# DLRM forward pass: embedding lookups, pairwise dot products, three-layer top network

A Trainium2 kernel in raw Bass, and a series of changes to it. Each change is traced through the code, then its result is given.

The kernel handles 512 samples as four tiles of 128. Eight embedding fields are looked up as one-hot matmuls over a high and a low part of each table, and eighteen are gathered by indirect DMA, transposed into `turn_ps` and moved into `vecs` by the scalar engine. For each sample a small matmul writes all slot products into `gram_ps`; the vector engine transposes them into `zfull`, the scalar and vector engines pick the pairs, and the tensor engine transposes these through `zt_ps` for the first dense layer. The last tile splits its `gram` in two, so that the products of the first 22 slots go ahead of the last two groups. Every engine runs its own queue, and counted semaphores order all sharing of PSUM banks, among them `y_ps` in the bank of `zt_ps` and half of the second layer in `h1_ps[0]`.

## The inputs

The reference program's inputs, by name, type and shape:

~~~text
r_dense_features: float32 [512, 128]
ids: int32 [512, 26]
tbl_0: float32 [125000, 128]
tbl_1: float32 [12500, 128]
tbl_2: float32 [1000, 128]
tbl_3: float32 [12500, 128]
tbl_4: float32 [1000, 128]
tbl_5: float32 [1250, 128]
tbl_6: float32 [1000, 128]
tbl_7: float32 [12500, 128]
tbl_8: float32 [1250, 128]
tbl_9: float32 [1250, 128]
tbl_10: float32 [12500, 128]
tbl_11: float32 [1250, 128]
tbl_12: float32 [1250, 128]
tbl_13: float32 [1000, 128]
tbl_14: float32 [1000, 128]
tbl_15: float32 [1250, 128]
tbl_16: float32 [1250, 128]
tbl_17: float32 [1000, 128]
tbl_18: float32 [1000, 128]
tbl_19: float32 [12500, 128]
tbl_20: float32 [1250, 128]
tbl_21: float32 [12500, 128]
tbl_22: float32 [12500, 128]
tbl_23: float32 [1000, 128]
tbl_24: float32 [1000, 128]
tbl_25: float32 [1250, 128]
W_top1: float32 [607, 512]
b_top1: float32 [512]
W_top2: float32 [512, 256]
b_top2: float32 [256]
W_top3: float32 [256, 1]
~~~

## The kernel

This version passes the check below.

~~~python
from contextlib import ExitStack
import numpy as np
import concourse.bass as bass
from concourse import mybir
F32 = mybir.dt.float32
F32R = mybir.dt.float32r
I32 = mybir.dt.int32
ALU = mybir.AluOpType
ACT = mybir.ActivationFunctionType
P = 128
BATCH, DIM, FIELDS = 512, 128, 26
TILES = BATCH // P
SLOTS = FIELDS + 1
H1, H2 = 512, 256
ONEHOT = [2, 4, 6, 13, 14, 17, 18, 23]
GATHERED = [f for f in range(FIELDS) if f not in ONEHOT]
NOH = len(ONEHOT)
FIXED = 1 + NOH
OH_ROWS = 1000
OH_PART = 125
OH_CH = OH_ROWS // OH_PART
DVE_CH = [OH_CH - 1 - j % 2 for j in range(NOH)]
GROUP = [4, 3, 3, 3, 3, 2]
GROUPS = len(GROUP)
GROUP_AT = [sum(GROUP[:i]) for i in range(GROUPS + 1)]
LATE_GROUPS = 2
EARLY_GROUPS = GROUPS - LATE_GROUPS
EARLY = FIXED + GROUP_AT[EARLY_GROUPS]
LATE = SLOTS - EARLY
HALF = EARLY // 2
LATE_HALF = (LATE - 1) // 2
ZCH = 3
ZK = HALF * HALF
ZB = HALF * (HALF - 1)
ZL = LATE * EARLY
ZC = ZL + LATE * LATE_HALF
assert GROUP_AT[-1] == len(GATHERED) and GROUPS % 2 == 0 and GROUPS == NOH - 2
assert EARLY % 2 == 0 and LATE % 2 == 1 and ZC <= ZK <= P
Z_WRAP = EARLY
Z_LATE = Z_WRAP + HALF - 1
Z_LATE_WRAP = Z_LATE + LATE
Z_ROWS = Z_LATE_WRAP + LATE_HALF
Z_STEPS = 4
ETS = SLOTS + 1
BLK = 32
QUADS = P // BLK
NT1, NT2 = H1 // P, H2 // P
def slot_fields():
    return [0] + [1 + f for f in ONEHOT] + [1 + f for f in GATHERED]
def w1_pair_rows():
    chunks = [
        [(f, f + step) for f in range(HALF) for step in range(1, HALF + 1)],
        [(f, (f + step) % EARLY) for f in range(HALF, EARLY) for step in range(1, HALF)],
        [(EARLY + k, f) for k in range(LATE) for f in range(EARLY)]
        + [(EARLY + k, EARLY + (k + step) % LATE) for k in range(LATE) for step in range(1, LATE_HALF + 1)],
    ]
    of = slot_fields()
    rows = []
    for chunk in chunks:
        rows.append([])
        for f, g in chunk:
            a, b = sorted((of[f], of[g]))
            if a == 0:
                rows[-1].append(DIM + b - 1)
            else:
                i, j = a - 1, b - 1
                rows[-1].append(DIM + FIELDS + i * FIELDS - i * (i + 1) // 2 + j - i - 1)
    return rows
def dlrm_tower(nc, ids, ids_oh, dense_t, oh_tables, tables, w1_pairs, w1_dense, w2, w3, b1, b2, ident, rows, out):
    ctx = ExitStack()
    with ctx:
        def sb(name, shape, dt=F32):
            return ctx.enter_context(nc.sbuf_tensor(name, shape, dt))
        def psum(name, shape):
            return ctx.enter_context(nc.psum_tensor(name, shape, F32))
        def sem(name):
            return ctx.enter_context(nc.semaphore(name))
        ids_sb = sb("ids_sb", [P, TILES * FIELDS], I32)
        ids_bc = sb("ids_bc", [OH_PART, NOH, BATCH], I32)
        ident_sb = sb("ident_sb", [P, P])
        rows_sb = sb("rows_sb", [OH_PART, 2 * OH_CH + 1])
        raw = sb("raw", [OH_PART, 2, OH_CH * DIM])
        hi = sb("hi", [OH_PART, 2, OH_CH, DIM], F32R)
        lo = sb("lo", [OH_PART, 2, OH_CH, DIM], F32R)
        onehot = sb("onehot", [OH_PART, 2, OH_CH, BATCH], F32R)
        dist = sb("dist", [OH_PART, BATCH])
        fixed = sb("fixed", [P, FIXED, BATCH])
        got = sb("got", [P, len(GATHERED), DIM])
        vecs = sb("vecs", [P, P, ETS])
        zfull = sb("zfull", [P, Z_ROWS, BLK])
        pairs = sb("pairs", [P, ZCH, ZK])
        zt = sb("zt", [ZK, ZCH, P])
        w1p_sb = sb("w1p_sb", [ZK, ZCH, H1])
        w1d_sb = sb("w1d_sb", [P, 2, H1])
        w1s_sb = sb("w1s_sb", [P, H1])
        w2_sb = sb("w2_sb", [P, NT1, H2])
        w3_sb = sb("w3_sb", [P, NT2])
        b1_sb = sb("b1_sb", [P, NT1])
        b2_sb = sb("b2_sb", [P, NT2])
        h1 = sb("h1", [P, NT1, P])
        h2 = sb("h2", [P, NT2, BATCH])
        y_sb = sb("y_sb", [P, TILES])
        turn_ps = [psum(f"turn_ps{i}", [P, 512]) for i in range(2)]
        gram_ps = psum("gram_ps", [P, BLK, BLK])
        zt_ps = psum("zt_ps", [P, 512])
        h1_ps = [psum(f"h1_ps{i}", [P, 512]) for i in range(2)]
        h2_ps = psum("h2_ps", [P, 512])
        h2_at = [h2_ps[:, 0:P], h1_ps[0][:, 0:P]]
        y_ps = zt_ps[:, ZCH * P:ZCH * P + TILES]
        ids_in = sem("ids_in")
        rows_in = sem("rows_in")
        bc_in = [sem(f"bc_in{j}") for j in range(NOH)]
        table_in = [sem(f"table_in{i}") for i in range(2)]
        ident_in = sem("ident_in")
        dense_in = sem("dense_in")
        weights_in = sem("weights_in")
        gathered = [sem(f"gathered{i}") for i in range(GROUPS)]
        hi_ready = sem("hi_ready")
        lo_ready = sem("lo_ready")
        oh_dve = sem("oh_dve")
        dist_ready = sem("dist_ready")
        oh_act = sem("oh_act")
        looked_up = sem("looked_up")
        fixed_ready = sem("fixed_ready")
        turned = sem("turned")
        vecs_fixed = sem("vecs_fixed")
        vecs_moved = sem("vecs_moved")
        gram_cleared = sem("gram_cleared")
        gram_done = sem("gram_done")
        z_ready = sem("z_ready")
        pairs_padded = sem("pairs_padded")
        pairs_act = sem("pairs_act")
        pairs_dve = sem("pairs_dve")
        zt_done = sem("zt_done")
        zt_ready = sem("zt_ready")
        w1_summed = sem("w1_summed")
        h1_done = sem("h1_done")
        h1a_ready = sem("h1a_ready")
        h1b_ready = sem("h1b_ready")
        h2_done = sem("h2_done")
        h2_ready = sem("h2_ready")
        h2_far_ready = sem("h2_far_ready")
        y_done = sem("y_done")
        y_ready = sem("y_ready")
        out_done = sem("out_done")
        def walk(row, slot, count, steps):
            z = zfull[:]
            return bass.AP(z.tensor, z.offset + BLK * row + slot, [z.ap[0], [BLK + 1, count], [BLK, steps]])
        chunk0 = pairs[:, 0, :].rearrange("b (f s) -> b f s", s=HALF), walk(1, 0, HALF, HALF)
        chunk1 = pairs[:, 1, 0:ZB].rearrange("b (f s) -> b f s", s=HALF - 1), walk(HALF + 1, HALF, HALF, HALF - 1)
        late_early = pairs[:, 2, 0:ZL].rearrange("b (k f) -> b k f", f=EARLY), zfull[:, Z_LATE:Z_LATE + LATE, 0:EARLY]
        late_late = pairs[:, 2, ZL:ZC].rearrange("b (k s) -> b k s", s=LATE_HALF), walk(Z_LATE + 1, EARLY, LATE, LATE_HALF)
        block = ctx.enter_context(nc.Block())
        @block.sync
        def _(sp):
            sp.dma_start(ids_sb[:], ids).then_inc(ids_in, 16)
            for j in range(NOH):
                if j >= 2:
                    sp.wait_ge(lo_ready, j - 1)
                sp.dma_start(ids_bc[:, j, :], ids_oh[j:j + 1, :].to_broadcast([OH_PART, BATCH])).then_inc(bc_in[j], 16)
                if j >= 1:
                    sp.dma_start(raw[:, j % 2, :], oh_tables[j]).then_inc(table_in[j % 2], 16)
                if j == 1:
                    sp.dma_start(ident_sb[:], ident).then_inc(ident_in, 16)
            sp.dma_start(fixed[:, 0, :], dense_t).then_inc(dense_in, 16)
            for there, here in ((w1p_sb, w1_pairs), (w1d_sb, w1_dense), (w2_sb, w2), (w3_sb, w3), (b1_sb, b1), (b2_sb, b2)):
                sp.dma_start(there[:], here).then_inc(weights_in, 16)
            sp.wait_ge(y_ready, 1)
            sp.dma_start(out, y_sb[:]).then_inc(out_done, 16)
            sp.wait_ge(out_done, 16)
        @block.gpsimd
        def _(pool):
            pool.wait_ge(ids_in, 16)
            for t in range(TILES):
                for i in range(GROUPS):
                    if t > 0:
                        pool.wait_ge(turned, GROUPS * (t - 1) + i + 1)
                    for k in range(GROUP_AT[i], GROUP_AT[i + 1]):
                        at = t * FIELDS + GATHERED[k]
                        nc.gpsimd.indirect_dma_start(
                            out=got[:, k, :], out_offset=None, in_=tables[k],
                            in_offset=bass.IndirectOffsetOnAxis(ap=ids_sb[:, at:at + 1], axis=0),
                        ).then_inc(gathered[i], 16)
        @block.scalar
        def _(act):
            act.dma_start(rows_sb[:], rows).then_inc(rows_in, 16)
            act.dma_start(raw[:, 0, :], oh_tables[0]).then_inc(table_in[0], 16)
            def look_up(j):
                if j < NOH:
                    act.wait_ge(table_in[j % 2], 16 * (j // 2 + 1))
                    if j >= 2:
                        act.wait_ge(looked_up, j - 1)
                    nc.scalar.activation(hi[:, j % 2].rearrange("p c d -> p (c d)"), raw[:, j % 2, :],
                                         ACT.Copy).then_inc(hi_ready, 1)
                    act.wait_ge(bc_in[j], 16)
                    act.wait_ge(rows_in, 16)
                    for c in range(DVE_CH[j], OH_CH):
                        n = sum(OH_CH - m for m in DVE_CH[:j]) + c - DVE_CH[j]
                        if n > 0:
                            act.wait_ge(oh_act, n)
                        nc.scalar.activation(dist[:], ids_bc[:, j, :], ACT.Square,
                                             bias=rows_sb[:, OH_CH + c:OH_CH + c + 1]).then_inc(dist_ready, 1)
                        act.wait_ge(dist_ready, n + 1)
                        nc.scalar.activation(onehot[:, j % 2, c, :], dist[:], ACT.Relu,
                                             bias=rows_sb[:, 2 * OH_CH:], scale=-1.0).then_inc(oh_act, 1)
                if j >= 1:
                    act.wait_ge(looked_up, j)
                    nc.scalar.activation(fixed[:, j, :], h1_ps[(j - 1) % 2][:, 0:BATCH],
                                         ACT.Copy).then_inc(fixed_ready, 1)
            def move_group(t, i):
                act.wait_ge(turned, GROUPS * t + i + 1)
                nc.scalar.activation(
                    vecs[:, :, FIXED + GROUP_AT[i]:FIXED + GROUP_AT[i + 1]].rearrange("d b s -> d s b"),
                    turn_ps[i % 2][:, 0:GROUP[i] * P].rearrange("d (s b) -> d s b", s=GROUP[i]),
                    ACT.Copy).then_inc(vecs_moved, 1)
            def move_fixed(t):
                nc.scalar.activation(vecs[:, :, 0:FIXED].rearrange("d b s -> d s b"),
                                     fixed[:, :, bass.ds(t * P, P)], ACT.Copy).then_inc(vecs_fixed, 1)
            def relu_h1a(t):
                act.wait_ge(h1_done, 2 * t + 1)
                for n in range(NT1 // 2):
                    nc.scalar.activation(h1[:, n, :], h1_ps[0][:, n * P:(n + 1) * P], ACT.Relu,
                                         bias=b1_sb[:, n:n + 1]).then_inc(h1a_ready, 1)
            def relu_h2(t):
                act.wait_ge(h2_done, NT2 * t + 1)
                nc.scalar.activation(h2[:, 0, bass.ds(t * P, P)], h2_at[0], ACT.Relu, bias=b2_sb[:, 0:1]).then_inc(h2_ready, 1)
            def early_pairs(t):
                act.wait_ge(z_ready, Z_STEPS * t + 1)
                nc.scalar.activation(*chunk0, ACT.Copy).then_inc(pairs_act, 1)
            def late_pairs(t):
                act.wait_ge(z_ready, Z_STEPS * t + 3)
                nc.scalar.activation(*late_early, ACT.Copy).then_inc(pairs_act, 1)
            for j in range(NOH):
                look_up(j)
                if j >= 2:
                    move_group(0, j - 2)
            act.wait_ge(fixed_ready, NOH - 1)
            act.wait_ge(dense_in, 16)
            nc.scalar.activation(vecs[:, :, 0:NOH].rearrange("d b s -> d s b"), fixed[:, 0:NOH, 0:P],
                                 ACT.Copy).then_inc(vecs_fixed, 1)
            act.wait_ge(looked_up, NOH)
            last_sum = h1_ps[(NOH - 1) % 2]
            nc.scalar.activation(vecs[:, :, NOH], last_sum[:, 0:P], ACT.Copy).then_inc(vecs_fixed, 1)
            nc.scalar.activation(fixed[:, NOH, :], last_sum[:, 0:BATCH], ACT.Copy).then_inc(fixed_ready, 1)
            act.wait_ge(weights_in, 6 * 16)
            act.wait_ge(fixed_ready, NOH)
            with act.Fori(1, TILES - 1) as t:
                act.wait_ge(gram_done, t)
                move_group(t, 0)
                move_group(t, 1)
                early_pairs(t - 1)
                late_pairs(t - 1)
                move_fixed(t)
                for i in range(2, GROUPS - 1):
                    move_group(t, i)
                relu_h1a(t - 1)
                move_group(t, GROUPS - 1)
                relu_h2(t - 1)
            act.wait_ge(gram_done, TILES - 1)
            move_group(TILES - 1, 0)
            move_group(TILES - 1, 1)
            early_pairs(TILES - 2)
            late_pairs(TILES - 2)
            move_fixed(TILES - 1)
            for i in range(2, EARLY_GROUPS):
                move_group(TILES - 1, i)
            relu_h1a(TILES - 2)
            for i in range(EARLY_GROUPS, GROUPS):
                move_group(TILES - 1, i)
            early_pairs(TILES - 1)
            relu_h2(TILES - 2)
            late_pairs(TILES - 1)
            relu_h1a(TILES - 1)
            relu_h2(TILES - 1)
            act.wait_ge(y_done, 1)
            nc.scalar.activation(y_sb[:], y_ps, ACT.Copy).then_inc(y_ready, 1)
        @block.vector
        def _(dve):
            nc.vector.memset(gram_ps[:], 0.0).then_inc(gram_cleared, 1)
            nc.vector.memset(pairs[:, 1, ZB:], 0.0).then_inc(pairs_padded, 1)
            nc.vector.memset(pairs[:, 2, ZC:], 0.0).then_inc(pairs_padded, 1)
            for j in range(NOH):
                dve.wait_ge(bc_in[j], 16)
                dve.wait_ge(rows_in, 16)
                if j >= 2:
                    dve.wait_ge(looked_up, j - 1)
                for c in range(DVE_CH[j]):
                    nc.vector.tensor_scalar(onehot[:, j % 2, c, :], ids_bc[:, j, :], rows_sb[:, c:c + 1], None,
                                            ALU.is_equal).then_inc(oh_dve, 1)
                    if c == 3:
                        dve.wait_ge(hi_ready, j + 1)
                        nc.vector.tensor_tensor(lo[:, j % 2].rearrange("p c d -> p (c d)"), raw[:, j % 2, :],
                                                hi[:, j % 2].rearrange("p c d -> p (c d)"),
                                                ALU.subtract).then_inc(lo_ready, 1)
            dve.wait_ge(weights_in, 6 * 16)
            nc.vector.tensor_tensor(w1s_sb[:], w1d_sb[:, 0, :], w1d_sb[:, 1, :], ALU.add).then_inc(w1_summed, 1)
            def turn_gram(rows, g0, g1):
                nc.vector.transpose(zfull[:, rows:rows + g1 - g0, :], gram_ps[:, :, g0:g1].rearrange("q b g -> q g b")
                                    ).then_inc(z_ready, 1)
            def early_products(t):
                dve.wait_ge(gram_done, t + 1)
                if not (isinstance(t, int) and t == 0):
                    dve.wait_ge(pairs_act, 2 * t)
                    dve.wait_ge(pairs_dve, 2 * t)
                    dve.wait_ge(zt_done, 2 * t)
                turn_gram(0, 0, EARLY)
                turn_gram(Z_WRAP, 0, HALF - 1)
            def late_products(t):
                if isinstance(t, int) and t == TILES - 1:
                    dve.wait_ge(gram_done, TILES + 1)
                turn_gram(Z_LATE, EARLY, SLOTS)
                turn_gram(Z_LATE_WRAP, EARLY, EARLY + LATE_HALF)
            def early_pairs(t):
                dve.wait_ge(z_ready, Z_STEPS * t + 2)
                nc.vector.tensor_copy(*chunk1).then_inc(pairs_dve, 1)
            def late_pairs(t):
                dve.wait_ge(z_ready, Z_STEPS * t + 4)
                nc.vector.tensor_copy(*late_late).then_inc(pairs_dve, 1)
            def zt_copy(t):
                dve.wait_ge(zt_done, 2 * t + 2)
                if not (isinstance(t, int) and t == 0):
                    dve.wait_ge(h1_done, 2 * t)
                nc.vector.tensor_copy(zt[:].rearrange("k c b -> k (c b)"), zt_ps[0:ZK, 0:ZCH * P]
                                      ).then_inc(zt_ready, 1)
            def relu_h1b(t):
                dve.wait_ge(h1_done, 2 * t + 2)
                if not (isinstance(t, int) and t == 0):
                    dve.wait_ge(h2_done, NT2 * t)
                for n in range(NT1 // 2, NT1):
                    m = n - NT1 // 2
                    nc.vector.tensor_scalar(h1[:, n, :], h1_ps[1][:, m * P:(m + 1) * P], b1_sb[:, n:n + 1], 0.0,
                                            ALU.add, ALU.max).then_inc(h1b_ready, 1)
            def relu_h2_far(t):
                dve.wait_ge(h2_done, NT2 * t + 2)
                nc.vector.tensor_scalar(h2[:, 1, bass.ds(t * P, P)], h2_at[1], b2_sb[:, 1:2], 0.0, ALU.add, ALU.max
                                        ).then_inc(h2_far_ready, 1)
            early_products(0)
            late_products(0)
            early_pairs(0)
            late_pairs(0)
            zt_copy(0)
            relu_h1b(0)
            with dve.Fori(1, TILES - 1) as t:
                early_products(t)
                late_products(t)
                early_pairs(t)
                late_pairs(t)
                relu_h2_far(t - 1)
                zt_copy(t)
                relu_h1b(t)
            early_products(TILES - 1)
            early_pairs(TILES - 1)
            relu_h2_far(TILES - 2)
            dve.wait_ge(zt_done, 2 * TILES - 1)
            dve.wait_ge(h1_done, 2 * (TILES - 1))
            nc.vector.tensor_copy(zt[:, 0:2, :].rearrange("k c b -> k (c b)"), zt_ps[0:ZK, 0:2 * P]).then_inc(zt_ready, 1)
            late_products(TILES - 1)
            late_pairs(TILES - 1)
            dve.wait_ge(zt_done, 2 * TILES)
            nc.vector.tensor_copy(zt[:, 2, :], zt_ps[0:ZK, 2 * P:3 * P]).then_inc(zt_ready, 1)
            relu_h1b(TILES - 1)
            relu_h2_far(TILES - 1)
        @block.tensor
        def _(pe):
            def look_up(j):
                if j >= 2:
                    pe.wait_ge(fixed_ready, j - 1)
                for c in range(OH_CH):
                    if c < DVE_CH[j]:
                        pe.wait_ge(oh_dve, sum(DVE_CH[:j]) + c + 1)
                    else:
                        pe.wait_ge(oh_act, sum(OH_CH - m for m in DVE_CH[:j]) + c - DVE_CH[j] + 1)
                    if c == 0:
                        pe.wait_ge(hi_ready, j + 1)
                    nc.tensor.matmul(h1_ps[j % 2][:, 0:BATCH], hi[:, j % 2, c, :], onehot[:, j % 2, c, :],
                                     start=(c == 0), stop=False)
                pe.wait_ge(lo_ready, j + 1)
                for c in range(OH_CH):
                    last = nc.tensor.matmul(h1_ps[j % 2][:, 0:BATCH], lo[:, j % 2, c, :], onehot[:, j % 2, c, :],
                                            start=False, stop=(c == OH_CH - 1))
                last.then_inc(looked_up, 1)
            def turn_group(t, i):
                pe.wait_ge(gathered[i], 16 * GROUP[i] * t + 16 * GROUP[i])
                if not (isinstance(t, int) and t == 0 and i < 2):
                    pe.wait_ge(vecs_moved, GROUPS * t + i - 1)
                for k in range(GROUP[i]):
                    last = nc.tensor.transpose(turn_ps[i % 2][:, k * P:(k + 1) * P], got[:, GROUP_AT[i] + k, :],
                                               ident_sb[:])
                last.then_inc(turned, 1)
            def gram(slots, columns):
                for b in range(BLK):
                    for j in range(QUADS):
                        last = nc.tensor.matmul(gram_ps[BLK * j:BLK * j + slots, b, columns[0]:columns[1]],
                                                vecs[:, BLK * j + b, 0:slots],
                                                vecs[:, BLK * j + b, columns[0]:columns[1]], start=True, stop=True)
                last.then_inc(gram_done, 1)
            def whole_gram(t):
                pe.wait_ge(vecs_fixed, t + 2)
                pe.wait_ge(vecs_moved, GROUPS * t + GROUPS)
                if not (isinstance(t, int) and t == 0):
                    pe.wait_ge(z_ready, Z_STEPS * t)
                gram(SLOTS, (0, SLOTS))
            def turn_pairs(t, chunks):
                for c in chunks:
                    pe.wait_ge(pairs_act if c == 0 else pairs_dve, 2 * t + 1 if c < 2 else 2 * t + 2)
                    if c == 2:
                        pe.wait_ge(pairs_act, 2 * t + 2)
                    last = nc.tensor.transpose(zt_ps[0:ZK, c * P:(c + 1) * P], pairs[:, c, :], ident_sb[:])
                    if c > 0:
                        last.then_inc(zt_done, 1)
            def layer1_dense(t):
                for n in range(NT1):
                    bank, col = h1_ps[n // 2], (n % 2) * P
                    nc.tensor.matmul(bank[:, col:col + P], w1s_sb[:, n * P:(n + 1) * P],
                                     fixed[:, 0, bass.ds(t * P, P)], start=(n % 2 == 0), stop=False,
                                     skip_group_check=True)
            def layer1_pairs(t, parts, chunks):
                pe.wait_ge(zt_ready, t + 2 if isinstance(t, int) and t == TILES - 1 and 2 in chunks else t + 1)
                for n in parts:
                    bank, col = h1_ps[n // 2], (n % 2) * P
                    for c in chunks:
                        last = nc.tensor.matmul(bank[:, col:col + P], w1p_sb[:, c, n * P:(n + 1) * P], zt[:, c, :],
                                                start=False, stop=(c == ZCH - 1), skip_group_check=True)
                    if n % 2 == 1 and 2 in chunks:
                        last.then_inc(h1_done, 1)
            def layer2(t):
                for m in range(NT2):
                    for n in range(NT1):
                        if m == 0:
                            half = NT1 // 2
                            pe.wait_ge(h1a_ready if n < half else h1b_ready, half * t + n % half + 1)
                        last = nc.tensor.matmul(h2_at[m], w2_sb[:, n, m * P:(m + 1) * P],
                                                h1[:, n, :], start=(n == 0), stop=(n == NT1 - 1))
                    last.then_inc(h2_done, 1)
            def banks_free(t):
                pe.wait_ge(h2_ready, t + 1)
                pe.wait_ge(h2_far_ready, t + 1)
            def layer3(t):
                pe.wait_ge(h2_ready, t + 1)
                pe.wait_ge(h2_far_ready, t + 1)
                for m in range(NT2):
                    last = nc.tensor.matmul(y_ps[:, t:t + 1], h2[:, m, t * P:(t + 1) * P], w3_sb[:, m:m + 1],
                                            start=(m == 0), stop=(m == NT2 - 1))
                if t == TILES - 1:
                    last.then_inc(y_done, 1)
            early = {1: [(0, 0)], 2: [(0, 1)], 3: [(0, 2)], 4: [(0, 3)], 5: [(0, 4)], 6: [(0, 5), (1, 0)], 7: [(1, 1)]}
            for j in range(NOH):
                look_up(j)
                if j == 0:
                    pe.wait_ge(ident_in, 16)
                for t, i in early.get(j, []):
                    turn_group(t, i)
            pe.wait_ge(gram_cleared, 1)
            pe.wait_ge(pairs_padded, 2)
            whole_gram(0)
            pe.wait_ge(weights_in, 6 * 16)
            pe.wait_ge(w1_summed, 1)
            pe.wait_ge(fixed_ready, NOH)
            with pe.Fori(1, TILES - 1) as t:
                turn_group(t, 2)
                turn_pairs(t - 1, range(ZCH))
                turn_group(t, 3)
                layer1_dense(t - 1)
                turn_group(t, 4)
                layer1_pairs(t - 1, range(NT1 - 1), range(ZCH))
                turn_group(t, 5)
                layer1_pairs(t - 1, [NT1 - 1], range(ZCH))
                whole_gram(t)
                layer2(t - 1)
                turn_group(t + 1, 0)
                turn_group(t + 1, 1)
                banks_free(t - 1)
            last_tile = TILES - 1
            turn_group(last_tile, 2)
            turn_pairs(last_tile - 1, range(ZCH))
            layer1_dense(last_tile - 1)
            layer1_pairs(last_tile - 1, range(NT1 - 1), range(ZCH))
            turn_group(last_tile, 3)
            layer1_pairs(last_tile - 1, [NT1 - 1], range(ZCH))
            pe.wait_ge(vecs_fixed, last_tile + 2)
            pe.wait_ge(vecs_moved, GROUPS * last_tile + EARLY_GROUPS)
            pe.wait_ge(z_ready, Z_STEPS * last_tile)
            gram(EARLY, (0, EARLY))
            turn_group(last_tile, 4)
            turn_group(last_tile, 5)
            layer2(last_tile - 1)
            pe.wait_ge(vecs_moved, GROUPS * TILES)
            pe.wait_ge(z_ready, Z_STEPS * last_tile + 2)
            gram(SLOTS, (0, SLOTS))
            turn_pairs(last_tile, [0, 1])
            banks_free(last_tile - 1)
            layer1_dense(last_tile)
            layer1_pairs(last_tile, range(NT1), [0, 1])
            turn_pairs(last_tile, [2])
            layer1_pairs(last_tile, range(NT1), [2])
            for t in range(TILES - 2):
                layer3(t)
            layer2(TILES - 1)
            layer3(TILES - 2)
            layer3(TILES - 1)
def kernel(**inputs):
    import concourse.bacc as bacc
    from concourse.bass_utils import run_bass_kernel_spmd
    a = {k: np.asarray(v) for k, v in inputs.items()}
    ids = a["ids"]
    w1 = a["W_top1"]
    row_of = (OH_CH * np.arange(OH_PART)[:, None] + np.arange(OH_CH)[None, :]).astype(np.float32)
    rows = np.concatenate([row_of, -row_of, np.ones((OH_PART, 1), np.float32)], axis=1)
    w1_pairs = np.zeros((ZK, ZCH, H1), w1.dtype)
    for c, chunk in enumerate(w1_pair_rows()):
        w1_pairs[:len(chunk), c, :] = w1[chunk]
    arrays = {
        "ids": ids.reshape(P, TILES * FIELDS),
        "ids_oh": np.stack([ids[:, f].reshape(P, TILES).T.reshape(BATCH) for f in ONEHOT]),
        "dense_t": a["r_dense_features"].reshape(P, TILES, DIM).transpose(2, 1, 0).reshape(DIM, BATCH),
        "oh_tables": np.stack([a[f"tbl_{f}"].reshape(OH_PART, OH_CH * DIM) for f in ONEHOT]),
        "w1_pairs": w1_pairs,
        "w1_dense": np.stack([w1[:DIM], w1[-DIM:]], axis=1),
        "w2": a["W_top2"].reshape(NT1, P, H2).transpose(1, 0, 2),
        "w3": a["W_top3"].reshape(NT2, P).T,
        "b1": a["b_top1"].reshape(NT1, P).T,
        "b2": a["b_top2"].reshape(NT2, P).T,
        "ident": np.eye(P, dtype=np.float32),
        "rows": rows,
    }
    for f in GATHERED:
        arrays[f"tbl_{f}"] = a[f"tbl_{f}"]
    arrays = {k: np.ascontiguousarray(v) for k, v in arrays.items()}
    nc = bacc.Bacc("TRN2", target_bir_lowering=False, num_devices=1)
    d = {k: nc.dram_tensor(k, v.shape, mybir.dt.from_np(v.dtype), kind="ExternalInput").ap()
         for k, v in arrays.items()}
    y = nc.dram_tensor("y", (BATCH, 1), F32, kind="ExternalOutput").ap()
    dlrm_tower(nc, d["ids"], d["ids_oh"], d["dense_t"], [d["oh_tables"][j] for j in range(NOH)],
               [d[f"tbl_{f}"] for f in GATHERED], d["w1_pairs"], d["w1_dense"], d["w2"], d["w3"],
               d["b1"], d["b2"], d["ident"], d["rows"], y.rearrange("(p t) o -> p (t o)", t=TILES))
    r = run_bass_kernel_spmd(nc, [arrays], core_ids=[0])
    return r.results[0]["y"]
~~~

## The check

Each version is built for the chip and then run in the instruction-level simulator with its race detector on. The run must end, and the outputs must be finite and agree with the reference within bounds. A version can fail by a data race (a PSUM bank conflict among them), a semaphore race, a deadlock, NaN or inf, wrong values, a read of memory that it has not written, or a refusal by the build. The simulator fills memory that was never written with NaN and refuses most reads of bytes that still belong to an earlier tile.

## Change 1, to the kernel above

~~~diff
--- before.py
+++ after.py
@@ -485,8 +485,7 @@
             turn_group(last_tile, 5)
             layer2(last_tile - 1)
             pe.wait_ge(vecs_moved, GROUPS * TILES)
-            pe.wait_ge(z_ready, Z_STEPS * last_tile + 2)
-            gram(SLOTS, (0, SLOTS))
+            gram(SLOTS, (EARLY, SLOTS))
             turn_pairs(last_tile, [0, 1])
             banks_free(last_tile - 1)
             layer1_dense(last_tile)
~~~

The last tile's second `gram` call computes only columns `EARLY` to `SLOTS`, and the `z_ready` wait in front of it is removed. Two things are to be checked: whether the second `gram` cannot write a `gram_ps` bank while `early_products(TILES - 1)` is reading it, and whether columns `EARLY` to `SLOTS` hold everything that `late_products(TILES - 1)` turns into values used later.

`early_products(TILES - 1)` starts at `gram_done` 4, which `gram(EARLY, (0, EARLY))` gives. It issues `turn_gram(0, 0, EARLY)` and `turn_gram(Z_WRAP, 0, HALF - 1)`, which read both 2 KiB banks of `gram_ps` and raise `z_ready` to 13 and 14.

On the tensor engine the last remaining `z_ready` wait is for 12, before the first `gram`. `layer2(last_tile - 1)` waits for `h1b_ready` 6, from a `relu_h1b` that the vector engine issues before these reads. `vecs_moved` 24 comes from the scalar engine, whose largest `z_ready` wait up to there is 11. No wait covers 13 or 14, so the second `gram` can write while the `Z_WRAP` transpose still reads. Columns 22 to 26 and 0 to 9 are disjoint, but the Trainium skill's page "PSUM — Partial Sum Buffer" has two engines collide on one bank and quadrant whatever the bytes.

`late_products(TILES - 1)` reads only columns 22 to 26, which this `gram` writes for all 27 slots, so the values suffice. The unordered bank access is a data race.

Verdict: it fails with a data race.

Result: the version failed with a data race.

~~~text
PsumBankConflict: PSUM bank conflict (core 0): PE WRITE(gram_ps) and the earlier DVE READ(gram_ps) both use PSUM bank 2, partitions 0-31, and nothing orders them: the earlier instruction is DVE instruction #95 and engine PE is only synchronized with DVE instructions through #93. Two engines may not access one 2048-byte PSUM bank within the same 32-partition quadrant at the same time, reads included and whether or not their bytes overlap (here partitions 0-127 on DVE and 0-26 on PE): the bank is one single-ported RAM per partition and the hardware does not arbitrate. On trn2 the NEFF runs to completion and NRT reports TRAINIUM_NC_ERROR_TYPE_PSUM_COLLISION (NRT_EXEC_COMPLETED_WITH_ERR, code 1004), a colliding read can return corrupted data and a colliding Activation or DVE write is mostly dropped; measured for every pairing of a PE write, an Activation read or write and a DVE read or write in one block, clean across quadrants and across banks. Order the two with a semaphore wait, or put them on different banks. (neuron-cc's scheduler fences such pairs, in a pass concourse does not run; Tile serializes the accesses to each PSUM bank.)
[cut]
~~~

## Change 2, to the kernel above

~~~diff
--- before.py
+++ after.py
@@ -265,10 +265,11 @@
             for i in range(2, EARLY_GROUPS):
                 move_group(TILES - 1, i)
             relu_h1a(TILES - 2)
+            relu_h2(TILES - 2)
             for i in range(EARLY_GROUPS, GROUPS):
                 move_group(TILES - 1, i)
-            early_pairs(TILES - 1)
-            relu_h2(TILES - 2)
+                if i == GROUPS - 2:
+                    early_pairs(TILES - 1)
             late_pairs(TILES - 1)
             relu_h1a(TILES - 1)
             relu_h2(TILES - 1)
@@ -348,9 +349,9 @@
                 relu_h2_far(t - 1)
                 zt_copy(t)
                 relu_h1b(t)
+            relu_h2_far(TILES - 2)
             early_products(TILES - 1)
             early_pairs(TILES - 1)
-            relu_h2_far(TILES - 2)
             dve.wait_ge(zt_done, 2 * TILES - 1)
             dve.wait_ge(h1_done, 2 * (TILES - 1))
             nc.vector.tensor_copy(zt[:, 0:2, :].rearrange("k c b -> k (c b)"), zt_ps[0:ZK, 0:2 * P]).then_inc(zt_ready, 1)
@@ -456,11 +457,11 @@
             pe.wait_ge(weights_in, 6 * 16)
             pe.wait_ge(w1_summed, 1)
             pe.wait_ge(fixed_ready, NOH)
+            layer1_dense(0)
             with pe.Fori(1, TILES - 1) as t:
                 turn_group(t, 2)
                 turn_pairs(t - 1, range(ZCH))
                 turn_group(t, 3)
-                layer1_dense(t - 1)
                 turn_group(t, 4)
                 layer1_pairs(t - 1, range(NT1 - 1), range(ZCH))
                 turn_group(t, 5)
@@ -470,10 +471,12 @@
                 turn_group(t + 1, 0)
                 turn_group(t + 1, 1)
                 banks_free(t - 1)
+                layer1_dense(t)
             last_tile = TILES - 1
             turn_group(last_tile, 2)
             turn_pairs(last_tile - 1, range(ZCH))
-            layer1_dense(last_tile - 1)
+            for t in range(TILES - 2):
+                layer3(t)
             layer1_pairs(last_tile - 1, range(NT1 - 1), range(ZCH))
             turn_group(last_tile, 3)
             layer1_pairs(last_tile - 1, [NT1 - 1], range(ZCH))
@@ -482,22 +485,19 @@
             pe.wait_ge(z_ready, Z_STEPS * last_tile)
             gram(EARLY, (0, EARLY))
             turn_group(last_tile, 4)
+            layer3(last_tile - 1)
+            layer1_dense(last_tile)
             turn_group(last_tile, 5)
-            layer2(last_tile - 1)
+            turn_pairs(last_tile, [0, 1])
             pe.wait_ge(vecs_moved, GROUPS * TILES)
             pe.wait_ge(z_ready, Z_STEPS * last_tile + 2)
             gram(SLOTS, (0, SLOTS))
-            turn_pairs(last_tile, [0, 1])
-            banks_free(last_tile - 1)
-            layer1_dense(last_tile)
-            layer1_pairs(last_tile, range(NT1), [0, 1])
+            layer1_pairs(last_tile, [0, 1], [0, 1])
             turn_pairs(last_tile, [2])
+            layer1_pairs(last_tile, [2, 3], [0, 1])
             layer1_pairs(last_tile, range(NT1), [2])
-            for t in range(TILES - 2):
-                layer3(t)
-            layer2(TILES - 1)
-            layer3(TILES - 2)
-            layer3(TILES - 1)
+            layer2(last_tile)
+            layer3(last_tile)
 def kernel(**inputs):
     import concourse.bacc as bacc
     from concourse.bass_utils import run_bass_kernel_spmd
~~~

The change moves `layer1_dense` one tile ahead and reorders the last tile's layers, pair transposes and ReLUs across the tensor, scalar and vector engines. Two things are to be checked: whether `h2_done` reaches the counts that `relu_h2(TILES - 2)` and `relu_h2_far(TILES - 2)` wait for, and whether the `layer3` writes to `y_ps` are safe beside `zt_copy(TILES - 2)` reading `zt_ps`.

`NT2` is 2, so each `layer2` adds 2 to `h2_done`. The loop runs it for tiles 0 and 1, which gives 4, and the diff deletes `layer2(last_tile - 1)`. `relu_h2(TILES - 2)` waits for 5 and `relu_h2_far(TILES - 2)` for 6. The tensor engine waits in `layer3(last_tile - 1)` for `h2_ready` 3, which only that `relu_h2` gives, and `layer2(last_tile)` stands behind it. This circle is a deadlock, but a later one.

`y_ps` is columns 384 to 387 of `zt_ps`, in the same 2 KiB bank. After the loop `turn_pairs(last_tile - 1, range(ZCH))` brings `zt_done` to 6, then `layer3(0)` and `layer3(1)` write `y_ps`. `zt_copy` of tile 2 needs only `zt_done` 6 and `h1_done` 4, both given before those writes. The tensor engine's wait for that copy, `zt_ready` 3, stands in `layer1_pairs`, after them.

Write and read are unordered on one bank: a data race. Both precede the blocked waits in their queues, so it is met first.

Verdict: it fails with a data race.

Result: the version failed with a data race.

~~~text
PsumBankConflict: PSUM bank conflict (core 0): DVE READ(zt_ps) and the earlier PE WRITE(zt_ps) both use PSUM bank 4, partitions 0-31, and nothing orders them: the earlier instruction is PE instruction #641 and engine DVE is only synchronized with PE instructions through #637. Two engines may not access one 2048-byte PSUM bank within the same 32-partition quadrant at the same time, reads included and whether or not their bytes overlap (here partitions 0-127 on PE and 0-120 on DVE): the bank is one single-ported RAM per partition and the hardware does not arbitrate. On trn2 the NEFF runs to completion and NRT reports TRAINIUM_NC_ERROR_TYPE_PSUM_COLLISION (NRT_EXEC_COMPLETED_WITH_ERR, code 1004), a colliding read can return corrupted data and a colliding Activation or DVE write is mostly dropped; measured for every pairing of a PE write, an Activation read or write and a DVE read or write in one block, clean across quadrants and across banks. Order the two with a semaphore wait, or put them on different banks. (neuron-cc's scheduler fences such pairs, in a pass concourse does not run; Tile serializes the accesses to each PSUM bank.)
[cut]
~~~

## Change 3, to the kernel above

~~~diff
--- before.py
+++ after.py
@@ -265,10 +265,11 @@
             for i in range(2, EARLY_GROUPS):
                 move_group(TILES - 1, i)
             relu_h1a(TILES - 2)
+            relu_h2(TILES - 2)
             for i in range(EARLY_GROUPS, GROUPS):
                 move_group(TILES - 1, i)
-            early_pairs(TILES - 1)
-            relu_h2(TILES - 2)
+                if i == GROUPS - 2:
+                    early_pairs(TILES - 1)
             late_pairs(TILES - 1)
             relu_h1a(TILES - 1)
             relu_h2(TILES - 1)
@@ -348,9 +349,9 @@
                 relu_h2_far(t - 1)
                 zt_copy(t)
                 relu_h1b(t)
+            relu_h2_far(TILES - 2)
             early_products(TILES - 1)
             early_pairs(TILES - 1)
-            relu_h2_far(TILES - 2)
             dve.wait_ge(zt_done, 2 * TILES - 1)
             dve.wait_ge(h1_done, 2 * (TILES - 1))
             nc.vector.tensor_copy(zt[:, 0:2, :].rearrange("k c b -> k (c b)"), zt_ps[0:ZK, 0:2 * P]).then_inc(zt_ready, 1)
@@ -456,11 +457,11 @@
             pe.wait_ge(weights_in, 6 * 16)
             pe.wait_ge(w1_summed, 1)
             pe.wait_ge(fixed_ready, NOH)
+            layer1_dense(0)
             with pe.Fori(1, TILES - 1) as t:
                 turn_group(t, 2)
                 turn_pairs(t - 1, range(ZCH))
                 turn_group(t, 3)
-                layer1_dense(t - 1)
                 turn_group(t, 4)
                 layer1_pairs(t - 1, range(NT1 - 1), range(ZCH))
                 turn_group(t, 5)
@@ -470,34 +471,34 @@
                 turn_group(t + 1, 0)
                 turn_group(t + 1, 1)
                 banks_free(t - 1)
+                layer1_dense(t)
             last_tile = TILES - 1
+            for t in range(TILES - 2):
+                layer3(t)
+            turn_pairs(last_tile - 1, range(ZCH))
+            layer1_pairs(last_tile - 1, range(NT1 - 1), range(ZCH))
             turn_group(last_tile, 2)
-            turn_pairs(last_tile - 1, range(ZCH))
-            layer1_dense(last_tile - 1)
-            layer1_pairs(last_tile - 1, range(NT1 - 1), range(ZCH))
+            layer1_pairs(last_tile - 1, [NT1 - 1], range(ZCH))
             turn_group(last_tile, 3)
-            layer1_pairs(last_tile - 1, [NT1 - 1], range(ZCH))
+            layer2(last_tile - 1)
             pe.wait_ge(vecs_fixed, last_tile + 2)
             pe.wait_ge(vecs_moved, GROUPS * last_tile + EARLY_GROUPS)
             pe.wait_ge(z_ready, Z_STEPS * last_tile)
             gram(EARLY, (0, EARLY))
             turn_group(last_tile, 4)
+            layer3(last_tile - 1)
+            layer1_dense(last_tile)
             turn_group(last_tile, 5)
-            layer2(last_tile - 1)
+            turn_pairs(last_tile, [0, 1])
             pe.wait_ge(vecs_moved, GROUPS * TILES)
             pe.wait_ge(z_ready, Z_STEPS * last_tile + 2)
             gram(SLOTS, (0, SLOTS))
-            turn_pairs(last_tile, [0, 1])
-            banks_free(last_tile - 1)
-            layer1_dense(last_tile)
-            layer1_pairs(last_tile, range(NT1), [0, 1])
+            layer1_pairs(last_tile, [0, 1], [0, 1])
             turn_pairs(last_tile, [2])
+            layer1_pairs(last_tile, [2, 3], [0, 1])
             layer1_pairs(last_tile, range(NT1), [2])
-            for t in range(TILES - 2):
-                layer3(t)
-            layer2(TILES - 1)
-            layer3(TILES - 2)
-            layer3(TILES - 1)
+            layer2(last_tile)
+            layer3(last_tile)
 def kernel(**inputs):
     import concourse.bacc as bacc
     from concourse.bass_utils import run_bass_kernel_spmd
~~~

The change issues `layer1_dense` one tile ahead and reorders the last two tiles' work on the tensor, scalar and vector engines. Two things are to be checked: whether the waits among `layer2(last_tile - 1)`, `relu_h2(TILES - 2)`, `early_pairs(TILES - 1)` and the `move_group` calls form no cycle, and whether each `layer1_dense` starts in `h1_ps` only after the previous tile's readers of those banks have finished.

`layer2(last_tile - 1)` follows `turn_group(last_tile, 3)`, so `turned` is 22 and `move_group(TILES - 1, 3)` passes; `layer1_pairs` has given `h1_done` 6 for both ReLUs. That `layer2` raises `h2_done` to 6, enough for `relu_h2(TILES - 2)` at 5 and `relu_h2_far(TILES - 2)` at 6. Next, `gram_done` 4 and `turned` 23 admit `early_products(TILES - 1)`, `move_group` 4 and `early_pairs(TILES - 1)`. `turn_group(last_tile, 5)` precedes the wait on those pairs, so `move_group` 5 gets `turned` 24. Every wait points to earlier work.

In the loop `layer1_dense(t)` stands behind `layer2(t - 1)`, which waits for both ReLUs of `h1_ps`, and `banks_free(t - 1)`, which waits for `relu_h2_far`, the reader of `h2_at[1]`. The last tile has `layer3(last_tile - 1)` with the same wait; `layer1_dense(0)` has `fixed_ready` 8.

`layer3(0)` and `layer3(1)` follow the `zt_ready` 2 wait and precede the transposes behind `zt_done` 6. Matmuls complete in program order (the Trainium skill, "TensorE: Matmul & The Clock Gate"), so `zt_copy` of tile 2 reads after them; `layer3(last_tile - 1)` stands likewise between the `zt_ready` 3 wait and the transposes behind `zt_done` 7.

Verdict: it passes the check.

Result: the version passed the check.

## Change 4, to the kernel above

~~~diff
--- before.py
+++ after.py
@@ -486,7 +486,7 @@
             layer2(last_tile - 1)
             pe.wait_ge(vecs_moved, GROUPS * TILES)
             pe.wait_ge(z_ready, Z_STEPS * last_tile + 2)
-            gram(SLOTS, (0, SLOTS))
+            gram(SLOTS, (EARLY, SLOTS))
             turn_pairs(last_tile, [0, 1])
             banks_free(last_tile - 1)
             layer1_dense(last_tile)
~~~

The last tile's second `gram` call now computes only columns `EARLY` to `SLOTS` for all slots, with the waits in front of it unchanged. Two things are to be checked: whether those columns of `gram_ps` supply every product that `late_early` and `late_late` take through `zfull`, and whether the `z_ready` wait keeps this `gram` behind both `turn_gram` reads of `early_products(TILES - 1)`.

`late_products(TILES - 1)` waits for `gram_done` 5 and turns columns 22 to 26 into `zfull` rows 32 to 36, and columns 22 and 23 into rows 37 and 38, with the slot as last index. `late_early` takes rows 32 to 36, slots 0 to 21. `late_late` takes row 33 + k + s and slot 22 + k, with k up to 4 and s up to 1: rows 33 to 38, slots 22 to 26. The second `gram` writes columns 22 to 26 for slots 0 to 26, which is all of that. In this tile columns 0 to 21 are read only by `early_products(TILES - 1)`, from the first `gram`, and `chunk0` and `chunk1` use slots up to 21 of them. All these matmuls have `start=True`, so none accumulates.

Three tiles of `Z_STEPS` 4 bring `z_ready` to 12, and the two early `turn_gram` calls make 13 and 14. Increments 15 and 16 need `gram_done` 5, which this `gram` itself gives. A count of 14 therefore means that both early reads have finished, and the wait holds the write behind them.

Verdict: it passes the check.

Result: the version passed the check.
